# A change to a kernel

A Trainium2 kernel in Tile. Each change is traced through the code before it is run; then its result is given, and at the end why.

## The inputs

From the reference program:

~~~python
kernel_name = 'mk_seq_preln_d2_jaxref_r4_53f6dd'
~~~

The reference program's inputs, by name, type and shape:

~~~text
L0_attn_x: float32 [4, 1024, 256]
L0_attn_ln_w: float32 [256]
L0_attn_ln_b: float32 [256]
L0_attn_Wi: float32 [64, 256]
L0_attn_bi: float32 [64]
L0_attn_Wf: float32 [64, 256]
L0_attn_bf: float32 [64]
L0_attn_Wz: float32 [64, 256]
L0_attn_bz: float32 [64]
L0_attn_Wo: float32 [64, 256]
L0_attn_bo: float32 [64]
L0_attn_Wp: float32 [256, 64]
L0_attn_bp: float32 [256]
L0_ffn_w12: float32 [8, 1024, 256]
L0_ffn_w3: float32 [8, 256, 512]
L0_ffn_gate_w: float32 [8, 256]
L1_attn_Q: float32 [64, 256, 16]
L1_attn_K: float32 [64, 256, 16]
L1_attn_V: float32 [64, 256, 16]
L1_attn_W: float32 [256, 64, 16]
L1_ffn_gate_w: bfloat16 [32, 256]
L1_ffn_bias: float32 [32]
L1_ffn_W1: bfloat16 [32, 256, 128]
L1_ffn_W3: bfloat16 [32, 256, 128]
L1_ffn_W2: bfloat16 [32, 128, 256]
L1_ffn_sw1: bfloat16 [128, 256]
L1_ffn_sw3: bfloat16 [128, 256]
L1_ffn_sw2: bfloat16 [256, 128]
~~~

## The kernel

This version passes the check below. Parts that the changes do not touch are left out, as marked.

~~~python
from contextlib import ExitStack
import concourse.bass as bass
import concourse.tile as tile
from concourse import mybir
from concourse._compat import with_exitstack
from concourse.masks import make_identity
F32 = mybir.dt.float32
BF16 = mybir.dt.bfloat16
I32 = mybir.dt.int32
AF = mybir.ActivationFunctionType
ALU = mybir.AluOpType
AX = mybir.AxisListType
# ... lines 13 to 15 left out
B, S, D = 4, 1024, 256
NC_ = D // P
NT = S // P
# ... lines 19 to 23 left out
NQ_A = -(-(B * S - E0 * (P - 1)) // P)
NQ_1 = (B * S + E0 * (P - 1)) // P
NQT = (B * S * K0 + E0 * (P - 1)) // P
NH, DH = 16, 64
E1, I1, K1 = 32, 128, 4
CAP = 2 * (2 * 512) * K1 // E1
# ... lines 30 to 60 left out
):
# ... lines 62 to 71 left out
    for pr in range(B // 2):
        for hf in range(2):
            for b in (2 * pr, 2 * pr + 1):
                half = slice(hf * NT // 2, (hf + 1) * NT // 2)
                nc.sync.dma_start(out=x[b][:, half, :D], in_=x_view[b][:, half, :])
# ... lines 77 to 88 left out
    def rstd(pool, var, name):
        r = pool.tile([P, NT], F32, name=f"r_{name}", tag="ln_r")
        nc.scalar.activation(r, var, AF.Sqrt, bias=eps_t)
        nc.vector.reciprocal(r, r)
        return r
    def ln_stats(pool, b, name):
        mv = pool.tile([P, NT, 2], F32, name=f"mv_{name}", tag="ln_mv")
        for i in range(NT):
            st = pool.tile([P, 6], F32, name=f"st_{name}_{i}", tag="ln_st")
            nc.vector.bn_stats(st, x[b][:, i, :D])
            nc.vector.bn_aggr(mv[:, i, :], st)
        return mv, rstd(pool, mv[:, :, 1], name)
    def normalized_T(pool, ps_pool, ps_tag, b, mv, r, name, evacuate, keep=None, bufs=None):
        for g in range(NT // 4):
# ... lines 103 to 106 left out
            for q in range(4):
                i = 4 * g + q
                xn = pool.tile([P, D], F32, name=f"xn_{name}_{i}", tag="ln_xn", bufs=bufs)
                nc.vector.tensor_scalar(
                    xn, x[b][:, i, :D], mv[:, i, 0:1], r[:, i : i + 1], ALU.subtract, ALU.mult
                )
                if keep is not None:
# ... lines 114 to 121 left out
    def l3_prepare(b, sm, ps, tag, bufs):
        nm = f"l3_{b}"
        mv, r = ln_stats(sm, b, nm)
        xT = xtp.tile([P, NC_, S], F32, name=f"l3_xT{b}", tag="xT")
        normalized_T(
            sm, ps, tag, b, mv, r, nm,
            lambda c, t0, pt: nc.vector.tensor_copy(xT[:, c, t0 : t0 + 512], pt), bufs=bufs,
# ... lines 129 to 136 left out
    with ExitStack() as ph:
        wff = ph.enter_context(tc.tile_pool(name="w_ffn", bufs=1))
        rt = ph.enter_context(tc.tile_pool(name="l2_route", bufs=1))
        mid = ph.enter_context(tc.tile_pool(name="l2_mid", bufs=2))
        sm = ph.enter_context(tc.tile_pool(name="l2_small", bufs=2))
        ps_t = ph.enter_context(tc.tile_pool(name="l2_pst", bufs=2, space=PSUM))
        ps_h = ph.enter_context(tc.tile_pool(name="l2_psh", bufs=1, space=PSUM))
# ... lines 144 to 149 left out
        HS = S // 2
        units0 = [(pr, hf) for pr in range(B // 2) for hf in range(2)]
# ... lines 152 to 185 left out
        slots = rt.tile([P, TT, E0], F32, name="slots0")
# ... lines 187 to 191 left out
        def scatter(idx, src):
# ... lines 193 to 196 left out
            for before in sent[-LAG + 1 :]:
                tc.declare_no_dep(i, before, reason="different rows")
# ... lines 199 to 201 left out
        def stats(u, name):
            pr, hf = units0[u]
# ... lines 204 to 207 left out
            half = slice(hf * HT0, (hf + 1) * HT0)
            return [x[2 * pr + par][:, half, D + 1] for par in range(2)]
        def rstd0(var, out, name):
            for par in range(2):
                r = sm.tile([P, HT0], F32, name=f"r_{name}_{par}", tag="r", bufs=4)
                nc.scalar.activation(r, var[par], AF.Sqrt, bias=eps_t)
                nc.vector.reciprocal(out[par], r)
        def transposed(u, name, evacuate):
            tiles = tiles_of(u)
            for par in range(2):
                xns = []
                for b, i in tiles[par * HT0 : (par + 1) * HT0]:
                    xn = sm.tile([P, D + 2], F32, name=f"xn_{name}_{b}_{i}", tag="xn", bufs=4)[:, :D]
                    nc.vector.tensor_scalar(
                        xn, x[b][:, i, :D], x[b][:, i, D : D + 1], x[b][:, i, D + 1 : D + 2],
                        ALU.subtract, ALU.mult,
                    )
                    xns.append(xn)
                for c in range(NC_):
                    pt = ps_t.tile([P, HS], F32, name=f"pt_{name}_{par}_{c}", tag="t")
                    for q in range(HT0):
                        nc.tensor.transpose(
                            pt[:, q * P : (q + 1) * P], xns[q][:, c * P : (c + 1) * P], ident
                        )
                    evacuate(c, par, pt)
        carry = {}
        def tiles_of(u):
            pr, hf = units0[u]
            return [(2 * pr + par, hf * HT0 + q) for par in range(2) for q in range(HT0)]
        def l1_unit(u):
            pr, hf = units0[u]
# ... lines 239 to 250 left out
            transposed(
                u, nm,
                lambda c, par, pt: nc.scalar.activation(
                    xT[:, par, c, :], pt, AF.Identity,
                    bias=lnwb_t[:, c, 1:2], scale=lnwb_t[:, c, 0:1],
                ),
            )
            for par in range(2):
                xs = x[2 * pr + par][:, hf * HT0 : (hf + 1) * HT0, :D]
                nc.vector.tensor_tensor(
                    xs, xs, bp_t.unsqueeze(1).to_broadcast([P, HT0, D]), ALU.add
# ... lines 262 to 265 left out
            for g in (1, 0, 2, 3):
# ... lines 267 to 274 left out
                if g < 2:
                    nc.vector.tensor_scalar(gates[g], pg, bias, -20.0, ALU.add, ALU.max)
                    nc.vector.tensor_scalar_min(gates[g], gates[g], 20.0)
                else:
                    nc.scalar.activation(
                        gates[g], pg, AF.Tanh if g == 2 else AF.Sigmoid, bias=bias
# ... lines 281 to 285 left out
            if hf == 0:
# ... lines 287 to 291 left out
            nc.vector.tensor_tensor_scan(m[:, 1:], lf, li, m0, ALU.add, ALU.max)
            nc.vector.tensor_add(lf, lf, m[:, :HS])
            nc.vector.tensor_sub(lf, lf, m[:, 1:])
            nc.scalar.activation(lf, lf, AF.Exp)
            nc.vector.tensor_sub(li, li, m[:, 1:])
            nc.scalar.activation(li, li, AF.Exp)
            nc.vector.tensor_mul(z, z, li)
            nc.vector.tensor_tensor_scan(cst, lf, z, c0, ALU.mult, ALU.add)
# ... lines 300 to 302 left out
            nc.scalar.activation(cst, cst, AF.Tanh)
            nc.vector.tensor_mul(o, o, cst)
            for q in range(0, HT0, 2):
# ... lines 306 to 315 left out
                for par in range(2):
                    i = hf * HT0 + q
                    xs = x[2 * pr + par][:, i : i + 2, :D]
                    nc.vector.tensor_add(xs, xs, pos_[par])
        def l2_route(u):
# ... lines 321 to 325 left out
            transposed(u, nm, lambda c, par, pt: nc.scalar.copy(xT[:, par, c, :], pt))
# ... lines 327 to 373 left out
            nc.scalar.activation(pr, pr, AF.Exp)
            nc.vector.tensor_mul(pr, pr, msk)
            den = sm.tile([P, NU], F32, name=f"den_{u}", tag="den")
            nc.vector.tensor_reduce(den, pr, AX.X, ALU.add)
            nc.vector.reciprocal(den, den)
            nc.vector.tensor_mul(pr, pr, den.unsqueeze(2).to_broadcast([P, NU, E0]))
            for k in range(K0):
# ... lines 381 to 385 left out
                nc.vector.tensor_reduce(prob[:, k, ts], pk, AX.X, ALU.add)
# ... lines 387 to 390 left out
        def l2_count(pn, op, name):
            n = 2 * NU + 1 if op == ALU.is_le else 4 * NU
            first = 1 if op == ALU.is_le else 0
            more = sm.tile([P, D + 2], F32, name=f"more_{name}", tag="xn", bufs=4)
            more = more[:, : E0 * (n - first)].rearrange("p (e n) -> p e n", e=E0)
            nc.vector.tensor_tensor(
                more, whole[:, first:n].unsqueeze(1).to_broadcast([P, E0, n - first]),
# ... lines 398 to 400 left out
            nc.vector.tensor_reduce(cnt, more, AX.X, ALU.add)
            return cnt
        def l2_cum(cnt, name):
            n = cnt.shape[-1]
            cum = rt.tile([P, n], F32, name=f"cum_{name}")
            nc.vector.tensor_tensor_scan(cum, ones[:, :n], cnt, 0.0, ALU.mult, ALU.add)
            return cum
        def l2_shift(cum, cnt, start, base, name):
            sh = rt.tile([P, E0], F32, name=f"shift_{name}")
            nc.vector.tensor_sub(sh, cum, cnt)
            if start is not None:
                nc.vector.tensor_sub(sh, sh, start)
            nc.vector.tensor_scalar(sh, sh, float(P), float(P * base), ALU.mult, ALU.add)
            return sh
        def l2_tiles(cum, shifts, base, skip, n, name):
# ... lines 416 to 431 left out
            for w in range(2):
# ... lines 433 to 437 left out
                nc.vector.tensor_reduce(f, prod, AX.X, ALU.add)
# ... lines 439 to 441 left out
                else:
                    off = rt.tile([P, n], F32, name=f"off_{name}")
                    nc.vector.tensor_scalar(
                        off, past[:, :, ns * E0 - 1], -1.0, float(-P), ALU.add, ALU.mult
                    )
                    pos = rt.tile([P, n], F32, name=f"tile_pos_{name}")
                    nc.vector.tensor_scalar(pos, tile_no[:, skip : skip + n], float(base), None, ALU.add)
                    nc.vector.tensor_mul(off, off, pos)
                    nc.vector.tensor_add(f, f, off)
                    nc.vector.tensor_scalar(
                        i, f, val[:, 1, 0:1], -1.0, ALU.add, ALU.add
# ... lines 453 to 455 left out
        def l2_back(ts, n, shifts, bounds, name):
# ... lines 457 to 462 left out
            for j, bound in enumerate(bounds):
                lim = rt.tile([P, E0], F32, name=f"lim_{name}_{j}")
                nc.vector.scalar_tensor_tensor(lim, bound, float(P), base1, ALU.mult, ALU.add)
# ... lines 466 to 472 left out
            for k in range(K0):
# ... lines 474 to 479 left out
                nc.vector.tensor_reduce(back[:, k, :], g, AX.X, ALU.add)
# ... lines 481 to 483 left out
        def l2_load(t, src, n):
# ... lines 485 to 490 left out
            for later in sent[n:]:
                tc.declare_no_dep(i, later, reason="rows of the second pair")
            for before in sent[n - LAG : n]:
                wait_for(i, before.name, "rows of the queue")
            return xg
        def l2_rows_T(t, xg, bank):
            nc.vector.tensor_scalar(
                xg[:, :D], xg[:, :D], xg[:, D : D + 1], xg[:, D + 1 :], ALU.subtract, ALU.mult
            )
            pt = bank[:, 0].rearrange("p (c m) -> p c m", c=NC_)
            for c in range(NC_):
                nc.tensor.transpose(pt[:, c, :], xg[:, c * P : (c + 1) * P], ident)
            xgT = mid.tile([P, NC_, P], F32, name=f"xgT0_{t}", tag="xgT", bufs=3)
            nc.vector.tensor_copy(xgT, pt)
            return xgT
        pace = [None]
        def l2_hidden(t, xgT, src):
# ... lines 508 to 514 left out
            for k, pt in enumerate((ph1, ph2)):
                for c in range(NC_):
                    nc.tensor.matmul(
                        pt, xgT[:, c, :], w[:, c, k * H0 : (k + 1) * H0],
                        start=(c == 0), stop=(c == NC_ - 1),
                    )
            hid = mid.tile([P, H0], F32, name=f"hid0_{t}", tag="hid")
            pace[0] = nc.scalar.activation(hid, ph1, AF.Silu).ins
            nc.vector.tensor_mul(hid, hid, ph2)
            return hid, e
        def l2_hidden_T(t, hid):
            pt = ps_h.tile([P, H0 // P, P], F32, name=f"phT_{t}", tag="ht")
            for c in range(H0 // P):
                nc.tensor.transpose(pt[:, c, :], hid[:, c * P : (c + 1) * P], ident)
            hidT = mid.tile([P, H0 // P, P], F32, name=f"hidT_{t}", tag="hidT")
            nc.scalar.copy(hidT, pt)
# ... lines 531 to 564 left out
                        py = late[0].tile([P, D], F32, name=f"py_{t}", tag="py")
# ... lines 566 to 569 left out
        def l2_take(u, n, back_i, col, rows, behind_inst, pool, tag):
# ... lines 571 to 583 left out
            def add():
                for k in range(K0):
                    nc.vector.scalar_tensor_tensor(
                        x[b][:, i, :D], ygs[k], prob[:, k, u * NU + n : u * NU + n + 1],
                        x[b][:, i, :D], ALU.mult, ALU.add,
                    )
            return add
# ... lines 591 to 597 left out
        pn1 = l2_lengths(1, "half")
        fullA = l2_count(pn1, ALU.is_le, "whole")
        cnt1 = l2_count(pn1, ALU.is_lt, "half")
# ... lines 601 to 603 left out
        done = rt.tile([P, E0], F32, name="done")
        nc.vector.tensor_sub(done, fullA, cumA)
        nc.vector.tensor_scalar(done, done, float(NQ_A), 0.0, ALU.add, ALU.max)
        nc.vector.tensor_tensor(done, done, fullA, ALU.min)
        seg = rt.tile([P, 2 * E0], F32, name="seg")
        nc.vector.tensor_sub(seg[:, :E0], cnt1, done)
        cumB1 = l2_cum(seg[:, :E0], "B1")
        shB1 = l2_shift(cumB1, seg[:, :E0], done, NQ_A, "B1")
        back1 = l2_back(slice(0, 2 * NU), 2 * NU, [shA, shB1], [done], "1")
# ... lines 613 to 629 left out
        half = (NQT - NQ_A) // 2
        listed.append(l2_tiles(cumB, [shB1, shB2], NQ_A, 0, half, "B"))
        listed.append(l2_tiles(cumB, [shB1, shB2], NQ_A, half, NQT - NQ_A - half, "C"))
        back2 = l2_back(slice(2 * NU, 4 * NU), 2 * NU, [shA, shB1, shB2], [done, cnt1], "2")
# ... lines 634 to 644 left out
        tiles = [
            (exp_i[0:1, j : j + 1], src_i[0:1, j : j + 1], n)
            for (exp_i, src_i), n in zip(listed, (nsent1, len(sent), len(sent)))
            for j in range(exp_i.shape[-1])
        ]
        with tc.manual_schedule(engines={mybir.EngineType.PE}):
            l2_experts(tiles, behind)
        later = [
            (lambda inst, pool, u=u, n=n: l2_take(u, n, back2, (u - 2) * NU, NQT, inst, pool, "ln_xn"))
            for u, n in in_sequence(2)
        ]
    l4 = ctx.enter_context(tc.tile_pool(name="l4", bufs=1, side="right"))
    l4s = ctx.enter_context(tc.tile_pool(name="l4_small", bufs=1, side="right"))
# ... lines 658 to 675 left out
    slot1 = l4_iota("slot1", E1, CAP, 1, 0)
    slot_no = l4_iota("slot_no", NSLOT // P, P, 1, 1)
    choice = l4_iota("choice", K1, 1, -FAR, 0)
    tok4 = l4_iota("tok4", TT, K1 * P, 0, K1)
    for b in range(B):
        nc.vector.tensor_copy(x[b][:, :, XP - 1], tok4[:, b * NT : (b + 1) * NT])
    zeros1 = l4s.tile([P, 512], F32, name="zeros1", tag="shid", bufs=2)[:, :XP]
    nc.gpsimd.memset(zeros1, 0.0)
    xs_rows = xs_d.rearrange("(g p j) w -> g p j w", p=P, j=8)
    for g in range(NSLOT // (8 * P)):
        nc.sync.dma_start(out=xs_rows[g], in_=zeros1.unsqueeze(1).to_broadcast([P, 8, XP]))
    yt_rows = yt_d.rearrange("(t p k) d -> t p k d", p=P, k=K1)
    for t in range(TT):
        nc.sync.dma_start(out=yt_rows[t], in_=zeros1[:, :D].unsqueeze(1).to_broadcast([P, K1, D]))
    gates1 = l4.tile([P, TT, K1], F32, name="gates1")
    class Scatters:
        LAG = 8
        def __init__(self, out, bound):
            self.out, self.bound, self.sent = out, bound, []
        def __call__(self, idx, src):
            i = nc.gpsimd.indirect_dma_start(
                out=self.out, out_offset=bass.IndirectOffsetOnAxis(ap=idx, axis=0),
                in_=src, in_offset=None, bounds_check=self.bound, oob_is_err=False,
            ).ins
            for before in self.sent[-self.LAG + 1 :]:
                tc.declare_no_dep(i, before, reason="different rows")
            if len(self.sent) >= self.LAG:
                wait_for(i, self.sent[-self.LAG].name, "lag")
            self.sent.append(i)
        def wait(self, i):
            for before in self.sent[-self.LAG :]:
                wait_for(i, before.name, "rows")
    to_slots = Scatters(xs_d, NSLOT - 1)
    to_tokens = Scatters(yt_d, B * S * K1 - 1)
    runs1 = []
    hid1 = {}
    def rstd_pieces(var, name):
        n = var.shape[-1]
        v = l4s.tile([P, NT], F32, name=f"v_{name}", tag="rs_v")[:, :n]
        nc.vector.tensor_scalar(v, var, EPS, None, ALU.add)
        e = l4s.tile([P, NT], I32, name=f"e_{name}", tag="rs_e")[:, :n]
        nc.vector.tensor_scalar(e, v.bitcast(I32), 1, None, ALU.logical_shift_right)
        y = l4s.tile([P, NT], I32, name=f"y_{name}", tag="rs_y")[:, :n]
        nc.vector.tensor_scalar(y, e, -1.0, float(0x5F3759DF), ALU.mult, ALU.add)
# ... lines 720 to 725 stand in the diff
            nc.vector.tensor_mul(var if k == 3 else y, y, t)
    def mm2(out, lhsT, rhs, start, stop):
        for par in range(2):
            r = slice(par * DH, (par + 1) * DH)
            nc.tensor.matmul(out[r], lhsT[:, r], rhs, start=start, stop=stop)
    def l4_route(b, h, sm, ps, tag):
        nm = f"l4_{b}_{h}"
        HT = NT // 2
        half = slice(h * HT, (h + 1) * HT)
        for i in range(h * HT, (h + 1) * HT):
# ... lines 736 to 744 stand in the diff
            nc.vector.tensor_scalar(
                xn, x[b][:, i, :D], x[b][:, i, D : D + 1], x[b][:, i, D + 1 : D + 2],
# ... lines 747 to 752 stand in the diff
            pt = ps.tile([P, 512], F32, name=f"pt_{nm}_{c}", tag=tag)
            for q in range(HT):
                nc.tensor.transpose(
                    pt[:, q * P : (q + 1) * P], xns[q][:, c * P : (c + 1) * P], ident
                )
            yield "post"
            nc.scalar.copy(xT[:, c, :], pt)
        yield "pe"
        pl = ps.tile([P, HT, E1], F32, name=f"pl_{nm}", tag=tag)
        for q in range(HT):
            for c in range(NC_):
                mm2(
                    pl[:, q, :], xT[:, c, q * P : (q + 1) * P], gate1_t[:, c, :],
                    c == 0, c == NC_ - 1,
                )
# ... lines 768 to 775 stand in the diff
            selx[:, :, :E1], score, bias1_t.unsqueeze(1).to_broadcast([P, HT, E1])
        )
        top = l4s.tile([P, HT, 8], F32, name=f"top_{nm}", tag="top1")
        for q in range(HT):
            nc.vector.max(top[:, q, :], selx[:, q, :E1])
        nc.vector.memset(top[:, :, K1:], LOWEST)
        yield "dve"
        rep = l4s.tile([P, HT, E1 + 8], F32, name=f"rep_{nm}", tag="rep1")
        for q in range(HT):
# ... lines 785 to 790 stand in the diff
        else:
            nc.vector.memset(run[:, 0, :], 0.0)
        runs1.append(run)
        for q in range(HT):
            nc.vector.tensor_add(run[:, q + 1, :], run[:, q, :], mask[:, q, :])
        yield "pe"
        pp = ps.tile([P, HT, E1], F32, name=f"pos_{nm}", tag=tag)
        for par in range(2):
            r = slice(par * DH, (par + 1) * DH)
            nc.tensor.matmul(pp[r], lower[:, r], mask, start=True, stop=False)
            nc.tensor.matmul(pp[r], ones[:, r], run[:, :HT, :], start=False, stop=True)
        yield "post"
        slot = l4s.tile([P, HT, E1], F32, name=f"slot_{nm}", tag="slot1")
# ... lines 804 to 814 stand in the diff
        nc.vector.tensor_add(none, none, srt)
        row = l4s.tile([P, HT, K1], I32, name=f"row_{nm}", tag="row1")
        nc.vector.tensor_scalar(row, none, 1.0, None, ALU.subtract)
        for q in range(HT):
            for k in range(K1):
                to_slots(row[:, q, k : k + 1], x[b][:, h * HT + q, :XP])
        hid = l4s.tile([P, 512], F32, name=f"sh_{nm}", tag="shid", bufs=2)
        for w in (sw1_t, sw3_t):
            yield "pe"
            pt = ps.tile([P, 512], F32, name=f"s{0 if w is sw1_t else 1}_{nm}", tag=tag)
            for c in range(NC_):
# ... lines 826 to 835 stand in the diff
        nc.vector.tensor_mul(score, score, mask)
        nc.vector.tensor_reduce(gsum, score, AX.X, ALU.add)
        nc.vector.tensor_scalar_max(gsum, gsum, 1e-12)
# ... lines 839 to 844 stand in the diff
            )
            nc.vector.tensor_mul(eq, eq, score)
            nc.vector.tensor_reduce(
                gates1[:, b * NT + h * HT : b * NT + (h + 1) * HT, k], eq, AX.X, ALU.add
            )
    def l4_shared(b, h, ps, tag):
        hid = hid1.pop((b, h))
        for th in range(2):
            yield "pe"
            py = ps.tile([P, 2, D], F32, name=f"sy_{b}_{h}_{th}", tag=tag)
            for tq in range(2):
                t = 2 * th + tq
                mm2(py[:, tq, :], hid[:, t * P : (t + 1) * P], sw2_t, True, True)
            yield "post"
            i = h * (NT // 2) + 2 * th
            nc.vector.tensor_add(x[b][:, i : i + 2, :D], py, x[b][:, i : i + 2, :D])
    def l3_prepare_pieces(b, sm, ps, tag):
        nm = f"l3_{b}"
        mv = sm.tile([P, NT, 2], F32, name=f"mv_{nm}", tag="ln_mv", bufs=1)
        for i in range(NT):
# ... lines 865 to 873 stand in the diff
            for i in range(4 * g, 4 * g + 4):
                xn = sm.tile([P, D], F32, name=f"xn_{nm}_{i}", tag="ln_xn", bufs=4)
                nc.vector.tensor_scalar(
# ... lines 877 to 882 stand in the diff
                for q in range(4):
                    nc.tensor.transpose(
                        pt[:, q * P : (q + 1) * P], xns[q][:, c * P : (c + 1) * P], ident
                    )
                yield "post"
                nc.vector.tensor_copy(xT[:, c, g * 512 : (g + 1) * 512], pt)
        xTs[b] = xT
    def drain(pieces):
        for _ in pieces:
            pass
    with ExitStack() as ph:
        wat = ph.enter_context(tc.tile_pool(name="w_att", bufs=1))
        sm = ph.enter_context(tc.tile_pool(name="l3_small", bufs=3))
        mid = ph.enter_context(tc.tile_pool(name="l3_mid", bufs=2))
        ps_s = ph.enter_context(tc.tile_pool(name="l3_pss", bufs=4, space=PSUM))
        ps_t = ph.enter_context(tc.tile_pool(name="l3_pst", bufs=2, space=PSUM))
        ps_a = ph.enter_context(tc.tile_pool(name="l3_psa", bufs=1, space=PSUM))
        ps_p = ph.enter_context(tc.tile_pool(name="l3_psp", bufs=1, space=PSUM))
        NP = NH // 2
        HT = NT // 2
        ident_b = wat.tile([P, P], BF16, name="ident_b")
        nc.vector.tensor_copy(ident_b, ident)
        mask = wat.tile([P, HT * P], F32, name="mask_a")
        nc.gpsimd.memset(mask, 0.0)
        nc.gpsimd.affine_select(
            out=mask[:, 3 * P :], in_=mask[:, 3 * P :], compare_op=ALU.is_ge, fill=-MASKED, base=0,
            pattern=[[-1, P]], channel_multiplier=1,
        )
        NW = NT * 6
        sel_i = sm.tile([NW, NT, 2, 3], I32, name="sel_i", tag="sel_i", bufs=1)
        nc.gpsimd.iota(sel_i, pattern=[[6, NT], [1, 2], [2, 3]], base=0, channel_multiplier=-1)
        sel_z = sm.tile([NW, NT, 2, 3], F32, name="sel_z", tag="sel_z", bufs=1)
        nc.vector.tensor_scalar(sel_z, sel_i, 0.0, None, ALU.is_equal)
        sel_r = sm.tile([NW, NT, 2], F32, name="sel_r", tag="sel_r", bufs=1)
        nc.vector.tensor_reduce(sel_r, sel_z, AX.X, ALU.add)
        sel = wat.tile([NW, NT, 2, DH], BF16, name="sel")
        nc.vector.tensor_copy(sel, sel_r.unsqueeze(3).to_broadcast([NW, NT, 2, DH]))
        wq_t = wat.tile([P, NC_, NH * DH], F32, name="wq_t")
        wk_t = wat.tile([P, NC_, NH * DH], F32, name="wk_t")
        wv_t = wat.tile([P, NC_, NH * DH], F32, name="wv_t")
        for cols in (slice(0, P), slice(P, NH * DH)):
            for w, src in ((wq_t, w_q), (wk_t, w_k), (wv_t, w_v)):
                nc.sync.dma_start(out=w[:, :, cols], in_=src[:, :, cols])
# ... lines 926 to 928 left out
        GROUPS = [(0, 1), (2, 3), (4,), (5,), (6,), (7,)]
        NG = len(GROUPS)
        units = [(b, p, g) for b in range(B) for p in range(NP) for g in range(NG)]
        NU3 = len(units)
        def parts(u):
            tiles = GROUPS[units[u][2]]
# ... lines 935 to 937 left out
        def queries(b, p, hf, keys):
            nm, w, to, scale = ("k", wk_t, ks, 1.0) if keys else ("q", wq_t, qs, -1.0 / 256.0)
            cols = slice(hf * 512, hf * 512 + 512)
            held = {}
            def pe():
                held[0] = pp = ps_p.tile([P, 512], F32, name=f"p{nm}_{b}_{p}_{hf}", tag="p")
                for c in range(NC_):
                    mm2(
                        pp, w[:, c, p * P : (p + 1) * P], xTs[b][:, c, cols], c == 0, c == NC_ - 1
                    )
            def post():
                if hf == 0:
                    to[b, p] = mid.tile([P, S], F32, name=f"{nm}_{b}_{p}", tag=nm)
                nc.scalar.mul(to[b, p][:, cols], held[0], scale)
            return pe, post
        def values(b, p, hf):
            held = {}
            def pe():
                held[0] = pv = ps_p.tile([P, HT, P], F32, name=f"pv_{b}_{p}_{hf}", tag="p")
                for q in range(HT):
                    i = hf * HT + q
                    for c in range(NC_):
                        mm2(
                            pv[:, q, :], xTs[b][:, c, i * P : (i + 1) * P],
                            wv_t[:, c, p * P : (p + 1) * P], c == 0, c == NC_ - 1,
                        )
            def post():
                if hf == 0:
                    vs[b, p] = mid.tile([P, NT, P], F32, name=f"v_{b}_{p}", tag="v")
                nc.vector.tensor_copy(vs[b, p][:, hf * HT : (hf + 1) * HT, :], held[0])
            return pe, post
        wbs, wTs = {}, {}
        def norm_parts(b, p):
# ... lines 971 to 974 left out
            nc.vector.reciprocal(w, l[:, :, 0, :])
# ... lines 976 to 980 left out
        def norm_T(b, p):
            held = {}
            def pe():
                held[0] = pw = ps_p.tile([NW, P], BF16, name=f"pw_{b}_{p}", tag="p")
                nc.tensor.transpose(pw, wbs[0].rearrange("p i a b -> p (i a b)"), ident_b)
            def post():
                wTs[0] = wT = sm.tile([NW, P], BF16, name=f"wT_{b}_{p}", tag="wT", bufs=1)
                nc.vector.tensor_copy(wT, held[0])
            return pe, post
        def norm(b, p, hf):
            held = {}
            def pe():
                held[0] = pb = ps_p.tile([P, HT, P], F32, name=f"pb_{b}_{p}_{hf}", tag="p")
                for q in range(HT):
                    nc.tensor.matmul(
                        pb[:, q, :], sel[:, hf * HT + q].rearrange("k a m -> k (a m)"), wTs[0],
                        start=True, stop=True,
                    )
            def post():
                y = ys[b, p][:, hf * 512 : (hf + 1) * 512]
                nc.vector.tensor_mul(y, y, held[0].rearrange("p q m -> p (q m)"))
            return pe, post
        def l3_out(b, ps, tag):
            y = [ys.pop((b, p)) for p in range(NP)]
            for i in range(NT):
                yield "pe"
# ... lines 1007 to 1009 left out
                yield "post"
                nc.vector.scalar_tensor_tensor(
                    x[b][:, i, :D], po, 0.0625, x[b][:, i, :D], ALU.mult, ALU.add
                )
        sps, ms, pes, pts, pTs, pas = {}, {}, {}, {}, {}, {}
        def scores(u, k):
            b, p, g = units[u]
            i, kc = parts(u)[k]
            n = width(i, kc)
            for par in range(2):
                rows = slice(par * DH, (par + 1) * DH)
                t = ps_s.tile([P, 512], F32, name=f"ps_{b}_{p}_{i}_{kc}_{par}", tag="s")
                nc.tensor.matmul(
                    t[:, :n], qs[b, p][rows, i * P : (i + 1) * P],
                    ks[b, p][rows, kc * 512 : kc * 512 + n], start=True, stop=True,
                )
                sps[u, k, par] = t
        def minimum(u, k, par):
            b, p, g = units[u]
            i, kc = parts(u)[k]
            n = width(i, kc)
            t = sps[u, k, par]
            if (u, i, par) not in ms:
                ms[u, i, par] = sm.tile([P, 2], F32, name=f"nm_{b}_{p}_{i}_{par}", tag="nm", bufs=8)
            m = ms[u, i, par]
            if kc < i // HT:
                nc.vector.tensor_reduce(m[:, 0:1], t, AX.X, ALU.min)
            else:
                nc.vector.tensor_tensor_reduce(
                    out=t[:, :n], in0=t[:, :n], in1=mask[:, 512 - n :], scale=1.0,
                    scalar=-LOWEST if kc == 0 else m[:, 0:1], op0=ALU.add, op1=ALU.min,
                    accum_out=m[:, 1:2],
                )
        def exps(u, k, par):
            b, p, g = units[u]
            i, kc = parts(u)[k]
            n = width(i, kc)
            pes[u, k, par] = pe = sm.tile(
                [P, 512], F32, name=f"pe_{b}_{p}_{i}_{kc}_{par}", tag="pe", bufs=8
            )
            inst = nc.scalar.activation(
                pe[:, :n], sps.pop((u, k, par))[:, :n], AF.Exp, bias=ms[u, i, par][:, 1:2],
                scale=-1.0, accum_out=ls[b, p][:, i, kc, par : par + 1],
            )
            if kc == i // HT:
                ms.pop((u, i, par))
            return inst.ins
        def transposes(u, k):
            b, p, g = units[u]
# ... lines 1059 to 1073 left out
        def transposed_out(u, k):
            b, p, g = units[u]
            tiles = GROUPS[g]
# ... lines 1077 to 1089 left out
        def weighted(u, blocks):
            b, p, g = units[u]
            tiles = GROUPS[g]
            i0, nb = tiles[0], tiles[-1] + 1
            hf = i0 // HT
            if blocks[0] == 0 and i0 % HT == 0:
                pas[0] = ps_a.tile([P, 512], F32, name=f"pa_{b}_{p}_{hf}", tag="a")
            for j in blocks:
                a = max(j - i0, 0)
                cols = slice((i0 + a) % HT * P, (tiles[-1] % HT + 1) * P)
                for par in range(2):
                    rows = slice(par * DH, (par + 1) * DH)
                    nc.tensor.matmul(
                        pas[0][rows, cols], vs[b, p][:, j, rows], pTs[u][:, j, par, a * P :],
                        start=(j == 0), stop=(j == nb - 1),
                    )
        def weighted_out(u):
            b, p, g = units[u]
            tiles = GROUPS[g]
            hf = tiles[0] // HT
            pTs.pop(u)
            if tiles[-1] % HT == HT - 1:
                if hf == 0:
                    ys[b, p] = mid.tile([P, S], F32, name=f"y_{b}_{p}", tag="y", bufs=NP + 2)
                nc.scalar.copy(ys[b, p][:, hf * 512 : (hf + 1) * 512], pas[0])
        class Beside:
            def __init__(self):
                self.jobs, self.job, self.next = [], None, None
            def step(self):
                if self.job is None:
                    if not self.jobs:
                        return
                    self.job = self.jobs.pop(0)
                try:
                    self.next = next(self.job)
                except StopIteration:
                    self.job = self.next = None
            def piece(self):
                if self.next != "pe":
                    return None
                return self.step, self.step
            def tick(self):
                if self.next in (None, "dve"):
                    self.step()
        beside = Beside()
        for what in range(2):
            for hf in range(2):
                for f in queries(0, 0, hf, what == 1):
                    f()
        for hf in range(2):
            for f in values(0, 0, hf):
                f()
# ... lines 1142 to 1148 stand in the diff
                pair, g = divmod(s, NG)
                b, p = divmod(pair, NP)
                here, before = (b, p), divmod(pair - 1, NP)
                ahead = divmod(pair + 1, NP)
                if g == 2 and p == 0 and 0 < b < B:
                    beside.jobs.append(l3_out(b - 1, ps_p, "p"))
                if (g, p) == ((2, 0) if b else (0, 4)) and b + 1 < B:
                    beside.jobs.append(l3_prepare_pieces(b + 1, sm, ps_p, "p"))
                if g == 2 and p == 0 and 0 < b < B:
                    beside.jobs += [l4_route(b - 1, h, sm, ps_p, "p") for h in range(2)]
                    beside.jobs += [l4_shared(b - 1, h, ps_p, "p") for h in range(2)]
# ... lines 1160 to 1172 stand in the diff
                    side = [queries(*ahead, 1, True), values(*ahead, 0)] if more else []
                else:
                    side = [values(*ahead, 1) if more else None, "beside"]
                side += [None] * (3 - len(side))
                def matmuls(k):
                    piece = side[k]
                    if piece == "beside":
                        piece = beside.piece()
                    if piece is not None:
                        piece[0]()
                        pending.append(piece[1])
                def readers():
                    while pending:
# ... lines 1186 to 1231 stand in the diff
                    added.append(later[s - 1](inst, sm))
            while pending:
                pending.pop(0)()
        with tc.manual_schedule():
            run_steps()
        while beside.jobs or beside.job is not None:
            beside.step()
        drain(l3_out(B - 1, ps_s, "s"))
        for h in range(2):
            drain(l4_route(B - 1, h, sm, ps_t, "t"))
    taken.close()
    with ExitStack() as ph:
        wmo = ph.enter_context(tc.tile_pool(name="w_moe", bufs=3))
        mid = ph.enter_context(tc.tile_pool(name="l4_mid", bufs=2))
        ps_t = ph.enter_context(tc.tile_pool(name="l4_pst", bufs=2, space=PSUM))
        ps_h = ph.enter_context(tc.tile_pool(name="l4_psh", bufs=2, space=PSUM))
        ps_y = ph.enter_context(tc.tile_pool(name="l4_psy", bufs=2, space=PSUM))
        def l4_weights(g):
            es = slice(8 * g, 8 * g + 8)
            tiles = []
            for nm, src, shape in (
                ("w1", e_w1, [P, 8, NC_, I1]), ("w3", e_w3, [P, 8, NC_, I1]), ("w2", e_w2, [P, 8, D])
            ):
                w = wmo.tile(shape, F32, name=f"{nm}_g{g}", tag=f"{nm}_g")
                nc.gpsimd.dma_start(out=w, in_=src[:, es])
                tiles.append(w)
            return tiles
        ew = {g: l4_weights(g) for g in range(3)}
        xs_view = xs_d.rearrange("(e c p) w -> e p c w", c=CAP // P, p=P)
        def l4_load(e):
            xg = mid.tile([P, 2, XP], F32, name=f"xg_{e}", tag="xg", bufs=4)
            to_slots.wait(nc.sync.dma_start(out=xg, in_=xs_view[e]).ins)
            return xg
        def l4_rows_T(e, xg):
            for s in range(2):
                nc.vector.tensor_scalar(
                    xg[:, s, :D], xg[:, s, :D], xg[:, s, D : D + 1], xg[:, s, D + 1 : D + 2],
                    ALU.subtract, ALU.mult,
                )
            eq = mid.tile([P, 2, K1], F32, name=f"heq_{e}", tag="heq")
            nc.vector.tensor_tensor(
                eq, xg[:, :, D + 2 : D + 2 + K1],
                slot_no[:, 2 * e : 2 * e + 2].unsqueeze(2).to_broadcast([P, 2, K1]), ALU.is_equal,
            )
            nc.vector.tensor_mul(eq, eq, choice.unsqueeze(1).to_broadcast([P, 2, K1]))
            to = mid.tile([P, 2], F32, name=f"to_{e}", tag="to")
            nc.vector.tensor_reduce(to, eq, AX.X, ALU.add)
            to_i = mid.tile([P, 2], I32, name=f"to_i_{e}", tag="to_i", bufs=4)
            nc.vector.scalar_tensor_tensor(to_i, to, float(FAR), xg[:, :, XP - 1], ALU.add, ALU.add)
            pt = ps_t.tile([P, NC_, CAP], F32, name=f"ptg_{e}", tag="t")
            for c in range(NC_):
                for s in range(2):
                    nc.tensor.transpose(
                        pt[:, c, s * P : (s + 1) * P], xg[:, s, c * P : (c + 1) * P], ident
                    )
            xgT = mid.tile([P, NC_, CAP], F32, name=f"xgT_{e}", tag="xgT")
            nc.scalar.copy(xgT, pt)
            return xgT, to_i
        def l4_hidden(e, xgT):
# ... lines 1291 to 1298 left out
            hid = mid.tile([P, CAP], F32, name=f"eh_{e}", tag="ehid")
            nc.scalar.activation(hid, p1, AF.Silu)
            nc.vector.tensor_mul(hid, hid, p3)
            return hid
        def l4_out(e, hid, to_i):
            py = ps_y.tile([P, 2, D], F32, name=f"ey_{e}", tag="y")
            for s in range(2):
                nc.tensor.matmul(
                    py[:, s, :], hid[:, s * P : (s + 1) * P], ew[e // 8][2][:, e % 8, :],
# ... lines 1308 to 1331 left out
        for t in range(TT):
# ... lines 1333 to 1337 left out
            for k in range(K1):
                nc.vector.scalar_tensor_tensor(
                    x[b][:, i, :D], yg[:, k, :], gates1[:, t, k : k + 1], x[b][:, i, :D],
                    ALU.mult, ALU.add,
# ... lines 1342 to 1373 left out
def kernel(**inputs):
    import concourse.bacc as bacc
    from concourse.bass_utils import run_bass_kernel_spmd
# ... lines 1377 to 1387 left out
~~~

## The check

Each version is built for the chip and then run in the instruction-level simulator with its race detector on. The run must end, and the outputs must be finite and agree with the reference within bounds. A version can fail by a data race, a semaphore race, a deadlock, NaN or inf, wrong values, a read of memory that it has not written, or a refusal by the build. The simulator fills memory that was never written with NaN and refuses most reads of bytes that still belong to an earlier tile. Tile gives a tile its slot at its first write; tiles of one tag take their slots in the order in which the code first writes them, while other ready work may be reordered; a deadlock over slots is found when the kernel is built.

## Change 1, to the kernel above

~~~diff
--- before.py
+++ after.py
@@ -720,6 +720,8 @@
         y = y.bitcast(F32)
         t = l4s.tile([P, NT], F32, name=f"t_{name}", tag="rs_t")[:, :n]
         for k in range(4):
+            if k % 2 == 0:
+                yield "dve"
             nc.vector.tensor_mul(t, y, y)
             nc.vector.tensor_mul(t, t, v)
             nc.vector.tensor_scalar(t, t, -0.5, 1.5, ALU.mult, ALU.add)
@@ -736,9 +738,8 @@
             st = l4s.tile([P, 6], F32, name=f"st_{nm}_{i}", tag="st1")
             nc.vector.bn_stats(st, x[b][:, i, :D])
             nc.vector.bn_aggr(x[b][:, i, D : D + 2], st)
-            if i % 2:
-                yield "dve"
-        rstd_pieces(x[b][:, half, D + 1], nm)
+            yield "dve"
+        yield from rstd_pieces(x[b][:, half, D + 1], nm)
         xns = []
         for i in range(h * HT, (h + 1) * HT):
             xn = sm.tile([P, D], F32, name=f"xn_{nm}_{i}", tag="ln_xn", bufs=4)
@@ -747,6 +748,8 @@
                 ALU.subtract, ALU.mult,
             )
             xns.append(xn)
+            if i % 2:
+                yield "dve"
         xT = l4s.tile([P, NC_, 512], F32, name=f"xT_{nm}", tag="xT1")
         for c in range(NC_):
             yield "pe"
@@ -768,8 +771,10 @@
         yield "post"
         score = l4s.tile([P, HT, E1], F32, name=f"score_{nm}", tag="score")
         nc.scalar.activation(score, pl, AF.Exp, scale=-1.0)
+        yield "dve"
         nc.vector.tensor_scalar(score, score, 1.0, None, ALU.add)
         nc.vector.reciprocal(score, score)
+        yield "dve"
         selx = l4s.tile([P, HT, E1 + 8], F32, name=f"selx_{nm}", tag="selx")
         nc.vector.memset(selx[:, :, E1:], LOWEST)
         nc.vector.tensor_add(
@@ -785,6 +790,7 @@
             nc.vector.match_replace(rep[:, q, :], top[:, q, :], selx[:, q, :], LOWEST)
         mask = l4s.tile([P, HT, E1], F32, name=f"mask_{nm}", tag="mask1")
         nc.vector.tensor_scalar(mask, rep[:, :, :E1], LOWEST, None, ALU.is_equal)
+        yield "dve"
         run = l4s.tile([P, HT + 1, E1], F32, name=f"run_{nm}", tag="run1", bufs=2)
         if runs1:
             nc.vector.tensor_copy(run[:, 0, :], runs1[-1][:, HT, :])
@@ -804,11 +810,13 @@
         nc.vector.tensor_add(slot, pp, slot1.unsqueeze(1).to_broadcast([P, HT, E1]))
         free = l4s.tile([P, HT, E1], F32, name=f"free_{nm}", tag="free1")
         nc.vector.scalar_tensor_tensor(free, pp, float(CAP), mask, ALU.is_lt, ALU.mult)
+        yield "dve"
         nc.vector.tensor_mul(slot, slot, free)
         srt = l4s.tile([P, HT, 8], F32, name=f"srt_{nm}", tag="srt1")
         for q in range(HT):
             nc.vector.max(srt[:, q, :], slot[:, q, :])
         srt = srt[:, :, :K1]
+        yield "dve"
         nc.vector.tensor_copy(x[b][:, half, D + 2 : D + 2 + K1], srt)
         none = l4s.tile([P, HT, K1], F32, name=f"none_{nm}", tag="none1")
         nc.vector.tensor_scalar(none, srt, 0.0, float(NSLOT + 1), ALU.is_equal, ALU.mult)
@@ -826,10 +834,10 @@
                 mm2(pt, w[:, c, :], xT[:, c, :], c == 0, c == NC_ - 1)
             yield "post"
             if w is sw1_t:
-                nc.scalar.activation(hid, pt, AF.Exp, scale=-1.0)
-                nc.vector.tensor_scalar(hid, hid, 1.0, None, ALU.add)
-                nc.vector.reciprocal(hid, hid)
-            nc.vector.tensor_mul(hid, hid, pt)
+                nc.scalar.activation(hid, pt, AF.Tanh, scale=0.5)
+                nc.vector.scalar_tensor_tensor(hid, hid, 1.0, pt, ALU.add, ALU.mult)
+            else:
+                nc.vector.scalar_tensor_tensor(hid, pt, 0.5, hid, ALU.mult, ALU.mult)
         hid1[b, h] = hid
         yield "dve"
         gsum = l4s.tile([P, HT], F32, name=f"gsum_{nm}", tag="gsum1")
@@ -839,6 +847,7 @@
         nc.vector.reciprocal(gsum, gsum)
         nc.vector.tensor_mul(score, score, gsum.unsqueeze(2).to_broadcast([P, HT, E1]))
         for k in range(K1):
+            yield "dve"
             eq = l4s.tile([P, HT, E1], F32, name=f"eq_{nm}_{k}", tag="eq1")
             nc.vector.tensor_tensor(
                 eq, slot, srt[:, :, k : k + 1].to_broadcast([P, HT, E1]), ALU.is_equal
@@ -865,9 +874,8 @@
             st = sm.tile([P, 6], F32, name=f"st_{nm}_{i}", tag="ln_st", bufs=1)
             nc.vector.bn_stats(st, x[b][:, i, :D])
             nc.vector.bn_aggr(mv[:, i, :], st)
-            if i % 2:
-                yield "dve"
-        rstd_pieces(mv[:, :, 1], nm)
+            yield "dve"
+        yield from rstd_pieces(mv[:, :, 1], nm)
         xT = xtp.tile([P, NC_, S], F32, name=f"l3_xT{b}", tag="xT")
         for g in range(NT // 4):
             xns = []
@@ -877,6 +885,8 @@
                     xn, x[b][:, i, :D], mv[:, i, 0:1], mv[:, i, 1:2], ALU.subtract, ALU.mult
                 )
                 xns.append(xn)
+                if i % 2:
+                    yield "dve"
             for c in range(NC_):
                 yield "pe"
                 pt = ps.tile([P, 512], F32, name=f"pt_{nm}_{g}_{c}", tag=tag)
@@ -1142,7 +1152,7 @@
         def run_steps():
             added, pending = [], []
             inst = None
-            for s in range(NU3 + 2):
+            for s in range(NU3 + 3):
                 su = s if s < NU3 else None
                 tu = s - 1 if 1 <= s <= NU3 else None
                 vu = s - 2 if s >= 2 else None
@@ -1160,13 +1170,14 @@
                 side = []
                 more = ahead[0] < B
                 if g == 0:
-                    side = ["beside", "beside", norm_T(*before) if pair else None]
+                    side = ["beside", "beside"]
                 elif g == 1:
-                    side = ["beside"] * 3
-                    if pair:
-                        side[0], side[2] = (norm(*before, hf) for hf in range(2))
+                    side = [norm_T(*before), norm(*before, 0), "beside"] if pair else ["beside"] * 2
                 elif g == 2:
-                    side = [queries(*ahead, 0, False) if more else None, "beside"]
+                    side = [
+                        norm(*before, 1) if pair else None,
+                        queries(*ahead, 0, False) if more else None, "beside",
+                    ]
                 elif g == 3:
                     side = [queries(*ahead, 1, False), queries(*ahead, 0, True)] if more else []
                 elif g == 4:
@@ -1186,46 +1197,40 @@
                         pending.pop(0)()
                 if tu is not None:
                     transposes(tu, 0)
-                readers()
-                if tu is not None:
                     transposed_out(tu, 0)
                 if su is not None:
                     if g == 0:
                         ls[here] = sm.tile([P, NT, 2, 2], F32, name=f"l_{b}_{p}", tag="l")
                     scores(su, 0)
+                    scores(su, 1)
                 if tu is not None:
                     transposes(tu, 1)
                 if su is not None:
-                    scores(su, 1)
-                    minimum(su, 0, 0)
-                    minimum(su, 1, 0)
+                    for par in range(2):
+                        minimum(su, 0, par)
+                        minimum(su, 1, par)
+                    exps(su, 0, 0)
+                    exps(su, 1, 0)
                 if tu is not None:
                     transposed_out(tu, 1)
-                if su is not None:
-                    exps(su, 0, 0)
-                    exps(su, 1, 0)
-                    minimum(su, 0, 1)
-                    minimum(su, 1, 1)
-                matmuls(0)
-                nb = GROUPS[units[vu][2]][-1] + 1 if vu is not None else 0
-                cut = nb // 2 if side[2] is not None else nb
-                if cut:
-                    weighted(vu, range(cut))
-                readers()
-                if su is not None:
-                    exps(su, 0, 1)
-                    inst = exps(su, 1, 1)
+                nb = GROUPS[units[vu][2]][-1] + 1 if vu is not None and vu < NU3 else 0
+                cuts = [-(-nb // 2), nb, nb] if side[2] is None else [-(-nb // 3), -(-2 * nb // 3), nb]
+                done = 0
+                for k in range(3):
+                    matmuls(k)
+                    if cuts[k] > done:
+                        weighted(vu, range(done, cuts[k]))
+                        done = cuts[k]
+                    readers()
+                    if k == 0 and su is not None:
+                        exps(su, 0, 1)
+                        inst = exps(su, 1, 1)
+                if nb:
+                    weighted_out(vu)
                 if g == 0 and pair:
                     norm_parts(*before)
-                matmuls(1)
-                if nb > cut:
-                    weighted(vu, range(cut, nb))
-                if side[2] is not None:
-                    readers()
-                    matmuls(2)
-                if vu is not None:
-                    weighted_out(vu)
-                beside.tick()
+                for _ in range(2):
+                    beside.tick()
                 if 3 <= s < len(later) + 3:
                     added.pop(0)()
                 if 1 <= s <= len(later):
~~~

### Trace

1. Hunks in order.
 - `rstd_pieces`: becomes a generator, two `yield "dve"` (k=0, k=2).
 - `l4_route` statistics: a yield per tile, `yield from rstd_pieces`.
 - `l4_route` `xns`: a yield after each odd tile (tag `ln_xn`, 4 buffers).
 - `score`/`selx`, `mask`/`run`, `free`/`srt`: five more yields.
 - Shared SiLU: Exp and reciprocal replaced by Tanh (`hid`, tag `shid`, PSUM `pt`).
 - The `eq` loop: a yield per k.
 - `l3_prepare_pieces`: a yield per statistics tile, two in rstd, two per group of `xns`.
 - `run_steps`: range NU3+3; `norm_T` moves to g=1, `norm(…,1)` to g=2 (PSUM tag `p`, 1 buffer).
 - Step body: scores, minima, exps, weighted pieces reordered (`s` 4 buffers, `a` 1); `beside.tick()` twice per step.

2. Tanh arithmetic. First pass gives `hid = (tanh(p1/2)+1)*p1`; second gives `(pt*0.5)*hid`, which is p3·p1·(1+tanh(p1/2))/2 = silu(p1)·p3. Each `scalar_tensor_tensor` has one PSUM tensor and one SBUF tensor; the Trainium skill's PSUM page allows VectorE at most one PSUM tensor input. Closed.

3. Does `norm_T` read weights before they are made? `norm_parts(*before)` runs at the end of step g=0, `norm_T` is k=0 of g=1, `norm(*before, 0)` is k=1, and `readers()` runs after each k, so `wTs[0]` exists. `norm(…,1)` needs the second half of `y`: unit g=5 of the preceding pair is `vu` at g=1, and `weighted_out(vu)` ends that step, before g=2. Closed.

4. Tail of the range. NU3 = 4·8·6 = 192. At s=194, g=2, pair=32, `vu`=192; `vu < NU3` makes nb=0, so `units[192]` is never read. `more` is False, and both `0 < b < B` and `b + 1 < B` fail for b=4, so no job is added. `norm(3,7,1)` runs there. Closed.

5. One slot for tag `p`: every `matmuls(k)` is followed by `readers()`, which empties `pending`. The post half of a piece is written before the next pe half. `s` slots: four scores per step, all freed by that step's `exps`. Closed.

6. Does the slower pace of `beside` meet any limit? Four limits or uses exist: `xTs[b+1]` by pair (b,7) g=2, `shid` with 2 buffers, the leftovers after `run_steps`, and `y` with `bufs=NP + 2` = 10 slots. The schedule must be run by hand. Per pair the calls to `beside.piece()` are g=0 two, g=1 one, g=2 one, g=5 one: five, none at g=3 or g=4. Each step has two ticks, each resuming the job once when `next` is None or "dve".

7. Yields per job now.
 - `l3_out`: eight pe/post pairs. The left-out lines between its "pe" and "post" yields are taken only as the body of one piece.
 - `l3_prepare_pieces`: 8+2 dve, then twice (2 dve, 2 pieces).
 - `l4_route`: 4+2+2 dve, three pieces (two transposes, logits), 4 dve, one piece, 2 dve, two pieces, then 5 dve.
 - `l4_shared`: two pieces.

8. First job, b=0: appended at s=24. Statistics take ticks at 24 to 27, rstd 28, `xns` 29; "pe" at 30, pieces at 31 and 32, then 35 and 36. It ends at s=36, before queries of (1,0) at s=44. Closed for b=0.

9. Batch of b=1, appended at s=50.
 - `l3_out(0)`: reaches "pe" at 50; pieces at 53, 54, 54, 55, 56, 59, 60, 60. Done at 60.
 - `l3_prepare_pieces(2)`: ticks 60 to 65, "pe" at 66, pieces 67, 68, 71, 72. Done at 72, before s=92.
 - `l4_route(0,0)`: ticks 72 to 75, "pe" at 76, pieces 77, 78, 78; ticks 78, 79; piece 80; ticks 80; pieces 83, 84; ticks 84 to 86. Ends at 86.
 - `l4_route(0,1)`: starts at 86, "pe" at 90, pieces 91, 92, 95; ticks 95, 96; piece 97; pieces 98, 101; ticks 101 to 103. Ends at 103.
 - `l4_shared(0,0)`: pieces 104, 107. `l4_shared(0,1)`: pieces 108, 108.

10. So `l3_out(1)`, queued at s=98, starts only at a tick of s=108. Its pieces fall at 109, 110, 113, 114, 114, 115, 116, 119. The last use of the `y` tiles of b=1 is at s=119.

11. When does `y` run out? `ys[b, p] = mid.tile(..., tag="y", bufs=NP + 2)` is first written by `nc.scalar.copy` in `weighted_out` for group (2,3), that is g=1, two steps after its scores. For (2,0), (2,1), (2,2) this is s=99, 105, 111. After (2,1) the ten slots hold (1,0) to (1,7), (2,0), (2,1). The write of (2,2) at s=111 needs a slot of b=1.

12. Can a slot of b=1 be free by s=111? `y = [ys.pop((b, p)) for p in range(NP)]` collects all eight for `l3_out`, whose NT pieces each produce 128 tokens. Each `y` tile spans all S = 1024 tokens, so token tile i=7 still needs every one of them, and that piece is emitted at s=119. By s=110 only i=0 and i=1 are out. No slot is free.

13. Could the wait be served by a later instruction? `run_steps()` stands under `tc.manual_schedule()`, so the written order holds. The ScalarE copy at s=111 would wait for TensorE matmuls at s=119. TensorE must first pass s=113, whose transposes use the exps of s=112; those are ScalarE work queued behind the blocked copy. `tc.manual_schedule()` keeps the written order on ScalarE and on TensorE, so neither side can overtake. That is a cycle.

14. Check of the count against the old code: one tick per step, but 4 dve in prepare and 2+1+1 in each route. There `l3_out(0)` ends at 60, prepare at 67, the routes at 77 and 89, and the shared jobs at 92 and 96, before s=98. `l3_out(1)` then starts at 98 and ends at 108, ahead of 111. The ten slots fit exactly that pace, so the counting method agrees with a passing version.

15. For b=1 the same limit is s=63 and `l3_out(0)` ends at 60, so the failure is first met at b=2. The later limits (`xTs[3]` at s=140) come after it.

16. Weighing: arithmetic, tail and PSUM reuse close. The extra yields delay the job queue past the `y` buffers by eight steps, on every schedule that keeps the written order. The forecast is a slot deadlock on tag `y` at the first write of `y_2_2`, found at build.

Verdict before the run: it deadlocks (chance of passing: 6 in 100).

### Result

The version deadlocked.

~~~text
DeadlockException: Deadlock detected!
Tile y_2_2_14953 (needed by I-14954, InstTensorCopy from kernel.py::1124) is waiting for a slot of tag 'y' of pool 'l3_mid' (bufs=10); all of that tag's slots are held by y_1_0_9332, y_1_1_9914, y_1_2_10479, y_1_3_11029, y_1_4_11560, y_1_5_12194, y_1_6_12724, y_1_7_13269, y_2_0_13881, y_2_1_14407.
Tile pt_2_2_5_1_1_14985 (needed by I-14987, InstMatmult from kernel.py::1078) is waiting for a slot of tag 't' of pool 'l3_pst' (bufs=2); all of that tag's slots are held by pt_2_2_5_0_0_14955, pt_2_2_5_1_0_14984.
If the tiles on a line above must be live at the same time, raise bufs= for their tag or give some of them another tag.
  line 1389, in kernel: with tile.TileContext(nc) as tc:
~~~

## Trying a fix

Steps 10 to 13 found this: `y_2_2` waits for tag `y` (bufs=10), held by `y_1_0` to `y_1_7`, `y_2_0` and `y_2_1`. The `pt_2_2_5_1_1` line follows from it. The repair must empty the job queue before s=98; more ticks cost no SBUF.

~~~diff
--- before.py
+++ after.py
@@ -1230,5 +1230,5 @@
                 if g == 0 and pair:
                     norm_parts(*before)
-                for _ in range(2):
+                for _ in range(3):
                     beside.tick()
                 if 3 <= s < len(later) + 3:
~~~

With three ticks, `l3_out(0)` ends at s=60, `l3_prepare_pieces(2)` at 68, the routes at 79 and 91, and the shared jobs at 95 and 96. `l3_out(1)` then runs from 98 to 108, before `y_2_2` at 111; the next batch repeats this 48 steps later. No buffer is added. The risk is a miscount, or a later fault in the reordered step body or the tail that the deadlock hid; steps 3 to 5 make that less likely. Chance of passing: 88 in 100.

The patched version passed the check.

The pass confirms that a faster job queue removes the slot wait; it was not run on a chip. The patch cures the fault and gives up some of the change's spacing between job pieces. The cause's "must empty the job queue before s=98" is too strict: a tick at s=100 that reaches "pe" still gives pieces from 101 and an end at 108. That the `pt_2_2_5_1_1` line follows is likely, resting on left-out lines. Adding `"beside"` to `side` at g == 3 and g == 4 is another possible way to shorten the queue.

## Why change 1 failed

The rule comes from the code and the message: tag `y` has `bufs=NP + 2`, and `l3_out` pops all eight `y` tiles of a batch and reads them until its last piece. So that piece must be issued before the third `y` tile of the next batch is first written. Before the change, fewer yields protected these lines: `l3_out(1)` ended at s=108, ahead of the write at 111.

On a chip. The build stops while the instructions are being ordered, so no program exists and nothing reaches a chip.

The trace in hindsight. The forecast was right. Steps 9 to 12 decided it: the job count, the eight held tiles and the write at s=111 all recount correctly.

Step 14 is false in places. In the old code, at g == 2 and g == 5 with `side[2]` None, the post half waits for the next step's `readers()`. So "the routes at 77 and 89" should be 78 and 90; "the shared jobs at 92 and 96, before s=98" should be 96 and 99; "then starts at 98" should be 99. Its end at 108 stands, and the patched version reaches the same end.

Step 12 rested on left-out lines of `l3_out`, step 13 on the cycle through ScalarE. The message has TensorE waiting on tag `t`, apparently at s=112, one step before the s=113 that step 13 names; its cause is likely the same blocked copy. The doubt over `y` is settled.

To carry over. When yields are added to jobs that run beside a manually ordered loop, recount by step when the job that holds a set of buffers ends, and compare that with the first write that needs one of them, here the ten `y` slots.
